# Dense layers of the DLRM tower software-pipelined one tile later across the PE, Vector and Scalar streams, with reworked semaphores

A Trainium2 kernel in raw Bass, reviewed for correctness before it was run.

## The reference

~~~python
import numpy as np
import jax
import jax.numpy as jnp
def _softmax(x, axis=-1):
    return jax.nn.softmax(x, axis=axis)
def _gelu(x):
    return jax.nn.gelu(x, approximate=True)
def _silu(x):
    return jax.nn.silu(x)
def _sigmoid(x):
    return jax.nn.sigmoid(x)
def _layernorm(x, axis=-1, eps=1e-05):
    m = jnp.mean(x, axis=axis, keepdims=True)
    v = jnp.var(x, axis=axis, keepdims=True)
    return (x - m) / jnp.sqrt(v + eps)
def _scatter_add(tgt, idx, src, axis=0):
    return tgt.at[idx].add(src)
def _segment_sum(src, seg, n):
    return jax.ops.segment_sum(src, seg, n)
kernel_name = 'mk_dlrm_tower_d1_rec_r8_ae9551'
def setup_inputs(seed: int=0):
    np.random.seed(seed)
    _w = jnp.asarray
    def _rec_inputs():
        import jax
        import jax.numpy as jnp
        _tk = jax.random.key(seed)
        dense_ctx = jax.random.normal(jax.random.fold_in(_tk, 190), (2048, 16), jnp.float32)
        ids = jnp.stack([jax.random.randint(jax.random.fold_in(_tk, 200 + f), (2048,), 0, v, jnp.int32) for f, v in enumerate([12500, 1000, 1250, 12500, 1250, 1250, 1000, 12500, 12500, 1250, 1250, 1250, 1250, 1250, 1250, 1250, 1250, 12500, 1000, 1250, 12500, 12500, 1250, 1000, 1000, 1000, 1250, 1250, 1000, 1250, 1250, 1000])], axis=1)
        tbl_0 = 0.05 * jax.random.normal(jax.random.fold_in(_tk, 500 + 0), (12500, 256), jnp.float32)
        tbl_1 = 0.05 * jax.random.normal(jax.random.fold_in(_tk, 500 + 1), (1000, 256), jnp.float32)
        tbl_2 = 0.05 * jax.random.normal(jax.random.fold_in(_tk, 500 + 2), (1250, 256), jnp.float32)
        tbl_3 = 0.05 * jax.random.normal(jax.random.fold_in(_tk, 500 + 3), (12500, 256), jnp.float32)
        tbl_4 = 0.05 * jax.random.normal(jax.random.fold_in(_tk, 500 + 4), (1250, 256), jnp.float32)
        tbl_5 = 0.05 * jax.random.normal(jax.random.fold_in(_tk, 500 + 5), (1250, 256), jnp.float32)
        tbl_6 = 0.05 * jax.random.normal(jax.random.fold_in(_tk, 500 + 6), (1000, 256), jnp.float32)
        tbl_7 = 0.05 * jax.random.normal(jax.random.fold_in(_tk, 500 + 7), (12500, 256), jnp.float32)
        tbl_8 = 0.05 * jax.random.normal(jax.random.fold_in(_tk, 500 + 8), (12500, 256), jnp.float32)
        tbl_9 = 0.05 * jax.random.normal(jax.random.fold_in(_tk, 500 + 9), (1250, 256), jnp.float32)
        tbl_10 = 0.05 * jax.random.normal(jax.random.fold_in(_tk, 500 + 10), (1250, 256), jnp.float32)
        tbl_11 = 0.05 * jax.random.normal(jax.random.fold_in(_tk, 500 + 11), (1250, 256), jnp.float32)
        tbl_12 = 0.05 * jax.random.normal(jax.random.fold_in(_tk, 500 + 12), (1250, 256), jnp.float32)
        tbl_13 = 0.05 * jax.random.normal(jax.random.fold_in(_tk, 500 + 13), (1250, 256), jnp.float32)
        tbl_14 = 0.05 * jax.random.normal(jax.random.fold_in(_tk, 500 + 14), (1250, 256), jnp.float32)
        tbl_15 = 0.05 * jax.random.normal(jax.random.fold_in(_tk, 500 + 15), (1250, 256), jnp.float32)
        tbl_16 = 0.05 * jax.random.normal(jax.random.fold_in(_tk, 500 + 16), (1250, 256), jnp.float32)
        tbl_17 = 0.05 * jax.random.normal(jax.random.fold_in(_tk, 500 + 17), (12500, 256), jnp.float32)
        tbl_18 = 0.05 * jax.random.normal(jax.random.fold_in(_tk, 500 + 18), (1000, 256), jnp.float32)
        tbl_19 = 0.05 * jax.random.normal(jax.random.fold_in(_tk, 500 + 19), (1250, 256), jnp.float32)
        tbl_20 = 0.05 * jax.random.normal(jax.random.fold_in(_tk, 500 + 20), (12500, 256), jnp.float32)
        tbl_21 = 0.05 * jax.random.normal(jax.random.fold_in(_tk, 500 + 21), (12500, 256), jnp.float32)
        tbl_22 = 0.05 * jax.random.normal(jax.random.fold_in(_tk, 500 + 22), (1250, 256), jnp.float32)
        tbl_23 = 0.05 * jax.random.normal(jax.random.fold_in(_tk, 500 + 23), (1000, 256), jnp.float32)
        tbl_24 = 0.05 * jax.random.normal(jax.random.fold_in(_tk, 500 + 24), (1000, 256), jnp.float32)
        tbl_25 = 0.05 * jax.random.normal(jax.random.fold_in(_tk, 500 + 25), (1000, 256), jnp.float32)
        tbl_26 = 0.05 * jax.random.normal(jax.random.fold_in(_tk, 500 + 26), (1250, 256), jnp.float32)
        tbl_27 = 0.05 * jax.random.normal(jax.random.fold_in(_tk, 500 + 27), (1250, 256), jnp.float32)
        tbl_28 = 0.05 * jax.random.normal(jax.random.fold_in(_tk, 500 + 28), (1000, 256), jnp.float32)
        tbl_29 = 0.05 * jax.random.normal(jax.random.fold_in(_tk, 500 + 29), (1250, 256), jnp.float32)
        tbl_30 = 0.05 * jax.random.normal(jax.random.fold_in(_tk, 500 + 30), (1250, 256), jnp.float32)
        tbl_31 = 0.05 * jax.random.normal(jax.random.fold_in(_tk, 500 + 31), (1000, 256), jnp.float32)
        _rk = jax.random.fold_in(_tk, 7)
        W_top1 = 0.0441942 * jax.random.normal(jax.random.fold_in(_tk, 801), (512, 512), jnp.float32)
        W_top2 = 0.0441942 * jax.random.normal(jax.random.fold_in(_tk, 802), (512, 256), jnp.float32)
        W_top3 = 0.0625 * jax.random.normal(jax.random.fold_in(_tk, 803), (256, 1), jnp.float32)
        b_top1 = jnp.zeros((512,), jnp.float32)
        b_top2 = jnp.zeros((256,), jnp.float32)
        return (dense_ctx, ids, tbl_0, tbl_1, tbl_2, tbl_3, tbl_4, tbl_5, tbl_6, tbl_7, tbl_8, tbl_9, tbl_10, tbl_11, tbl_12, tbl_13, tbl_14, tbl_15, tbl_16, tbl_17, tbl_18, tbl_19, tbl_20, tbl_21, tbl_22, tbl_23, tbl_24, tbl_25, tbl_26, tbl_27, tbl_28, tbl_29, tbl_30, tbl_31, W_top1, b_top1, W_top2, b_top2, W_top3)
    dense_ctx, ids, tbl_0, tbl_1, tbl_2, tbl_3, tbl_4, tbl_5, tbl_6, tbl_7, tbl_8, tbl_9, tbl_10, tbl_11, tbl_12, tbl_13, tbl_14, tbl_15, tbl_16, tbl_17, tbl_18, tbl_19, tbl_20, tbl_21, tbl_22, tbl_23, tbl_24, tbl_25, tbl_26, tbl_27, tbl_28, tbl_29, tbl_30, tbl_31, W_top1, b_top1, W_top2, b_top2, W_top3 = _rec_inputs()
    def _L0_rec_setup():
        import jax, jax.numpy as jnp
        import numpy as np
        B, N, D = (1024, 32, 256)
        key = jax.random.key(seed)
        x = jax.random.normal(key, (B, N, D), dtype=jnp.float32)
        return {'x': x}
    _L0_rec_all = _L0_rec_setup()
    _L0_rec_in = {k: v for k, v in _L0_rec_all.items() if k in ()}
    del _L0_rec_all
    return {'dense_ctx': dense_ctx, 'ids': ids, 'tbl_0': tbl_0, 'tbl_1': tbl_1, 'tbl_2': tbl_2, 'tbl_3': tbl_3, 'tbl_4': tbl_4, 'tbl_5': tbl_5, 'tbl_6': tbl_6, 'tbl_7': tbl_7, 'tbl_8': tbl_8, 'tbl_9': tbl_9, 'tbl_10': tbl_10, 'tbl_11': tbl_11, 'tbl_12': tbl_12, 'tbl_13': tbl_13, 'tbl_14': tbl_14, 'tbl_15': tbl_15, 'tbl_16': tbl_16, 'tbl_17': tbl_17, 'tbl_18': tbl_18, 'tbl_19': tbl_19, 'tbl_20': tbl_20, 'tbl_21': tbl_21, 'tbl_22': tbl_22, 'tbl_23': tbl_23, 'tbl_24': tbl_24, 'tbl_25': tbl_25, 'tbl_26': tbl_26, 'tbl_27': tbl_27, 'tbl_28': tbl_28, 'tbl_29': tbl_29, 'tbl_30': tbl_30, 'tbl_31': tbl_31, 'W_top1': W_top1, 'b_top1': b_top1, 'W_top2': W_top2, 'b_top2': b_top2, 'W_top3': W_top3}
def reference(dense_ctx, ids, tbl_0, tbl_1, tbl_2, tbl_3, tbl_4, tbl_5, tbl_6, tbl_7, tbl_8, tbl_9, tbl_10, tbl_11, tbl_12, tbl_13, tbl_14, tbl_15, tbl_16, tbl_17, tbl_18, tbl_19, tbl_20, tbl_21, tbl_22, tbl_23, tbl_24, tbl_25, tbl_26, tbl_27, tbl_28, tbl_29, tbl_30, tbl_31, W_top1, b_top1, W_top2, b_top2, W_top3):
    import jax
    import jax.numpy as jnp
    def _L0_rec_ref(x):
        import jax, jax.numpy as jnp
        import numpy as np
        B, N, D = (1024, 32, 256)
        b, n, d = x.shape
        iu, ju = jnp.triu_indices(n, k=1)
        dots = jnp.einsum('bnd,bmd->bnm', x, x)
        return dots[:, iu, ju]
    e = jnp.stack([tbl_0[ids[:, 0]], tbl_1[ids[:, 1]], tbl_2[ids[:, 2]], tbl_3[ids[:, 3]], tbl_4[ids[:, 4]], tbl_5[ids[:, 5]], tbl_6[ids[:, 6]], tbl_7[ids[:, 7]], tbl_8[ids[:, 8]], tbl_9[ids[:, 9]], tbl_10[ids[:, 10]], tbl_11[ids[:, 11]], tbl_12[ids[:, 12]], tbl_13[ids[:, 13]], tbl_14[ids[:, 14]], tbl_15[ids[:, 15]], tbl_16[ids[:, 16]], tbl_17[ids[:, 17]], tbl_18[ids[:, 18]], tbl_19[ids[:, 19]], tbl_20[ids[:, 20]], tbl_21[ids[:, 21]], tbl_22[ids[:, 22]], tbl_23[ids[:, 23]], tbl_24[ids[:, 24]], tbl_25[ids[:, 25]], tbl_26[ids[:, 26]], tbl_27[ids[:, 27]], tbl_28[ids[:, 28]], tbl_29[ids[:, 29]], tbl_30[ids[:, 30]], tbl_31[ids[:, 31]]], axis=1)
    z = _L0_rec_ref(e)
    z = z.reshape(z.shape[0], -1)
    h = jnp.concatenate([z, dense_ctx], axis=1)
    h = jnp.maximum(h @ W_top1 + b_top1, 0.0)
    h = jnp.maximum(h @ W_top2 + b_top2, 0.0)
    y = h @ W_top3
    return y
_drawn_inputs = setup_inputs
def setup_inputs(seed=0):
    import zlib
    import numpy as np
    out = dict(_drawn_inputs(seed))
    spreads = {'b_top1': (0.0, 0.1), 'b_top2': (0.0, 0.1)}
    factors = {}
    for name, (base, spread) in spreads.items():
        noise = np.random.default_rng([zlib.crc32(name.encode()), seed]).standard_normal(out[name].shape)
        drawn = base * np.exp(spread * noise) if base else spread * noise
        out[name] = jnp.asarray(drawn.astype(out[name].dtype))
    for name, factor in factors.items():
        out[name] = (out[name] * factor).astype(out[name].dtype)
    return out
~~~

## The kernel before

This version passed the check below.

~~~python
from contextlib import ExitStack
import concourse.bass as bass
from concourse import mybir
P = 128
F32 = mybir.dt.float32
U32 = mybir.dt.uint32
ALU = mybir.AluOpType
ACT = mybir.ActivationFunctionType
N_FEAT = 32
DEPTH = 256
HALVES = DEPTH // P
N_DENSE = 16
QUADS = P // 4
GROUP = 8
GROUPS = QUADS // GROUP
PAIRS = N_FEAT // 2
SLOTS = 8
K_TILES = 5
LATE = 24 * 16
CORNERS = LATE + 8 * 16
CORNER = 8 * 8
def pair_rows():
    def row(m, i):
        return i * (2 * N_FEAT - i - 1) // 2 + (m - i - 1) if i < m else -1
    rows = [row(m, i) for m in range(8, 32) for i in range(16)]
    rows += [row(m, i) for m in range(24, 32) for i in range(16, 32)]
    for corner in (0, 16):
        rows += [row(corner + m, corner + i) for m in range(8) for i in range(8)]
    n_pairs = N_FEAT * (N_FEAT - 1) // 2
    for c in range(N_DENSE):
        rows[CORNERS + CORNER * (c // 8) + c % 8] = n_pairs + c
    assert sorted(r for r in rows if r >= 0) == list(range(n_pairs + N_DENSE))
    return rows
def build(nc, ids, dense, tables, w1, b1, w2, b2, w3, y):
    batch = dense.shape[0]
    TILES = batch // P
    H1, H2 = w1.shape[2], w2.shape[1]
    M1, M2 = H1 // P, H2 // P
    with ExitStack() as ctx:
        def sb(name, shape, dt=F32):
            return ctx.enter_context(nc.sbuf_tensor(name, shape, dt))
        def ps(name, shape):
            return ctx.enter_context(nc.psum_tensor(name, shape, F32))
        def sem(name):
            return ctx.enter_context(nc.semaphore(name))
        ids_sb = [sb(f"ids_sb{k}", [P, N_FEAT], U32) for k in range(2)]
        X = sb("X", [P, N_FEAT, DEPTH])
        XT = [sb(f"XT{k}", [P, HALVES, P, N_FEAT]) for k in range(2)]
        Z = sb("Z", [P, N_FEAT, QUADS])
        T = sb("T", [P, N_FEAT, N_FEAT])
        C = sb("C", [P, K_TILES * P])
        TT = sb("TT", [P, K_TILES, P])
        h1 = sb("h1", [P, M1, P])
        h2 = sb("h2", [P, M2, P])
        y_sb = sb("y_sb", [1, batch])
        dense_sb = sb("dense_sb", [P, TILES, N_DENSE])
        w1_sb = sb("w1_sb", [P, K_TILES, H1])
        w2_sb = sb("w2_sb", [P, M1, H2])
        w3_sb = sb("w3_sb", [P, M2])
        b1_sb = sb("b1_sb", [P, M1])
        b2_sb = sb("b2_sb", [P, M2])
        ident = sb("ident", [P, P])
        xt_ps = [ps(f"xt_ps{k}", [P, 2, HALVES, P]) for k in range(2)]
        dots_ps = [ps(f"dots_ps{k}", [P, GROUP, P]) for k in range(2)]
        bank_a = ps("bank_a", [P, 4, P])
        bank_b = ps("bank_b", [P, 4, P])
        banks = [bank_a, bank_b]
        ids_landed = [sem(f"ids_landed{k}") for k in range(2)]
        gathered = [sem(f"gathered{f}") for f in range(N_FEAT)]
        dense_landed = sem("dense_landed")
        w1_landed = sem("w1_landed")
        w2_landed = sem("w2_landed")
        small_landed = sem("small_landed")
        ident_zeroed = sem("ident_zeroed")
        ident_ready = sem("ident_ready")
        ids_waited = sem("ids_waited")
        slots_waited = sem("slots_waited")
        turned = sem("turned")
        xt_by_dve = sem("xt_by_dve")
        xt_by_act = sem("xt_by_act")
        dots_done = sem("dots_done")
        z_by_dve = sem("z_by_dve")
        z_by_act = sem("z_by_act")
        z_turned = sem("z_turned")
        c_by_act = sem("c_by_act")
        c_turned = sem("c_turned")
        tt_by_dve = sem("tt_by_dve")
        tt_by_act = sem("tt_by_act")
        h1_summed = sem("h1_summed")
        h1_ready = sem("h1_ready")
        h2_summed = sem("h2_summed")
        h2_ready = sem("h2_ready")
        y_summed = sem("y_summed")
        y_ready = sem("y_ready")
        y_stored = sem("y_stored")
        y_q = y_sb[:, :].rearrange("o (t q j) -> o t j q", q=QUADS, j=4)
        ids_tiles = ids.bitcast(U32).rearrange("(t p) f -> t p f", p=P)
        block = ctx.enter_context(nc.Block())
        @block.sync
        def _(sp):
            def load_ids(t, k):
                sp.dma_start(ids_sb[k][:, :], ids_tiles[t]).then_inc(ids_landed[k], 16)
            load_ids(0, 0)
            load_ids(1, 1)
            dense_q = dense.rearrange("(t q j) c -> j q t c", j=4, q=QUADS)
            for j in range(4):
                sp.dma_start(dense_sb[32 * j:32 * j + 32, :, :], dense_q[j]).then_inc(dense_landed, 16)
            sp.dma_start(w1_sb[:, :, :], w1.rearrange("k p n -> p k n")).then_inc(w1_landed, 16)
            sp.dma_start(w2_sb[:, :, :], w2.rearrange("(k p) n -> p k n", p=P)).then_inc(w2_landed, 16)
            sp.dma_start(b1_sb[:, :], b1).then_inc(small_landed, 16)
            sp.dma_start(b2_sb[:, :], b2).then_inc(small_landed, 16)
            sp.dma_start(w3_sb[:, :], w3).then_inc(small_landed, 16)
            with sp.Fori(1, TILES // 2) as i:
                for k in range(2):
                    sp.wait_ge(turned, PAIRS * (2 * i + k - 1))
                    sp.dma_start(ids_sb[k][:, :], ids_tiles[2 * i + k]).then_inc(ids_landed[k], 16)
            sp.wait_ge(y_ready, TILES)
            sp.dma_start(y.rearrange("b o -> o b"), y_sb[:, :]).then_inc(y_stored, 16)
            sp.wait_ge(y_stored, 16)
        @block.gpsimd
        def _(pool):
            def gather_tile(t, k, first=False):
                pool.wait_ge(ids_landed[k], 8 * (t - k) + 16)
                pool.sem_inc(ids_waited, 1)
                for f in range(N_FEAT):
                    if not first and f % SLOTS == 0:
                        pool.wait_ge(turned, PAIRS * (t - 1) + (f + SLOTS) // 2)
                        pool.sem_inc(slots_waited, 1)
                    pool.indirect_dma_start(
                        X[:, f, :], None, tables[f], bass.IndirectOffsetOnAxis(ids_sb[k][:, f:f + 1], 0)
                    ).then_inc(gathered[f], 16)
            gather_tile(0, 0, first=True)
            pool.memset(ident[:, :], 0.0).then_inc(ident_zeroed, 1)
            pool.wait_ge(ident_zeroed, 1)
            pool.affine_select(out=ident[:, :], in_=ident[:, :], compare_op=ALU.not_equal, fill=1.0,
                               base=0, pattern=[[-1, P]], channel_multiplier=1).then_inc(ident_ready, 1)
            with pool.Fori(1, TILES // 2) as i:
                gather_tile(2 * i - 1, 1)
                gather_tile(2 * i, 0)
            gather_tile(TILES - 1, 1)
        @block.tensor
        def _(pe):
            def turn_pair(t, pair, first=False):
                if not (first and pair < 2):
                    pe.wait_ge((xt_by_dve, xt_by_act)[pair % 2], PAIRS // 2 * t + pair // 2)
                for e in range(2):
                    f = 2 * pair + e
                    pe.wait_ge(gathered[f], 16 * (t + 1))
                    for h in range(HALVES):
                        last = pe.transpose(xt_ps[pair % 2][:, e, h, :], X[:, f, h * P:(h + 1) * P], ident[:, :])
                last.then_inc(turned, 1)
            def dots_of(u, k, quad, first=False):
                if quad == 0:
                    pe.wait_ge(xt_by_dve, PAIRS // 2 * (u + 1))
                    pe.wait_ge(xt_by_act, PAIRS // 2 * (u + 1))
                g = quad // GROUP
                if quad % GROUP == 0 and not (first and g < 2):
                    pe.wait_ge(z_by_dve, GROUPS * u + g - 1)
                    pe.wait_ge(z_by_act, GROUPS * u + g - 1)
                for h in range(HALVES):
                    rows = XT[k][:, h, 4 * quad:4 * quad + 4, :].rearrange("p j f -> p (j f)")
                    last = pe.matmul(dots_ps[g % 2][:, quad % GROUP, :], rows, rows,
                                     start=(h == 0), stop=(h == HALVES - 1))
                if quad % GROUP == GROUP - 1:
                    last.then_inc(dots_done, 1)
            def layers(u, first=False):
                pe.wait_ge(c_by_act, u + 1)
                if not first:
                    pe.wait_ge(y_ready, u)
                for n in range(K_TILES):
                    out = bank_a[:, n, :] if n < 4 else bank_b[:, 0, :]
                    last = pe.transpose(out, C[:, n * P:(n + 1) * P], ident[:, :])
                last.then_inc(c_turned, 1)
                if first:
                    pe.wait_ge(w1_landed, 16)
                pe.wait_ge(tt_by_dve, u + 1)
                pe.wait_ge(tt_by_act, u + 1)
                for m in range(M1):
                    if m >= 2:
                        pe.wait_ge(h1_ready, M1 * u + m - 1)
                    for k in range(K_TILES):
                        last = pe.matmul(banks[m % 2][:, m, :], w1_sb[:, k, m * P:(m + 1) * P], TT[:, k, :],
                                         start=(k == 0), stop=(k == K_TILES - 1))
                    last.then_inc(h1_summed, 1)
                if first:
                    pe.wait_ge(w2_landed, 16)
                pe.wait_ge(h1_ready, M1 * (u + 1))
                for m in range(M2):
                    for k in range(M1):
                        last = pe.matmul(banks[m % 2][:, m, :], w2_sb[:, k, m * P:(m + 1) * P], h1[:, k, :],
                                         start=(k == 0), stop=(k == M1 - 1))
                    last.then_inc(h2_summed, 1)
                if first:
                    pe.wait_ge(small_landed, 48)
                pe.wait_ge(h2_ready, M2 * (u + 1))
                for k in range(M2):
                    last = pe.matmul(bank_a[0:1, 3, :], w3_sb[:, k:k + 1], h2[:, k, :],
                                     start=(k == 0), stop=(k == M2 - 1))
                last.then_inc(y_summed, 1)
            def tile_step(t, k, first=False):
                for pair in range(PAIRS):
                    turn_pair(t, pair)
                    dots_of(t - 1, k, 2 * pair, first)
                    dots_of(t - 1, k, 2 * pair + 1, first)
                layers(t - 1, first)
            pe.wait_ge(ident_ready, 1)
            for pair in range(PAIRS):
                turn_pair(0, pair, first=True)
            tile_step(1, 0, first=True)
            with pe.Fori(1, TILES // 2) as i:
                tile_step(2 * i, 1)
                tile_step(2 * i + 1, 0)
            for quad in range(QUADS):
                dots_of(TILES - 1, 1, quad)
            layers(TILES - 1)
        def copy_dots(engine_copy, g, j):
            lanes = slice(32 * j, 32 * j + 32)
            src = dots_ps[g % 2][lanes, :, 32 * j:32 * j + 32]
            dst = Z[lanes, :, g * GROUP:(g + 1) * GROUP].rearrange("p m q -> p q m")
            return engine_copy(dst, src)
        def copy_turned(engine_copy, k, pair):
            dst = XT[k][:, :, :, 2 * pair:2 * pair + 2].rearrange("p h b e -> p e h b")
            return engine_copy(dst, xt_ps[pair % 2][:, :, :, :])
        @block.vector
        def _(dve):
            def copy(dst, src):
                return dve.tensor_copy(dst, src)
            def even_pair(t, k, pair, early=False):
                dve.wait_ge(turned, PAIRS * t + pair + 1)
                if pair == 0 and not early:
                    dve.wait_ge(dots_done, GROUPS * (t - 1))
                copy_turned(copy, k, pair).then_inc(xt_by_dve, 1)
            def dots_group(u, g):
                dve.wait_ge(dots_done, GROUPS * u + g + 1)
                copy_dots(copy, g, 0)
                copy_dots(copy, g, 1).then_inc(z_by_dve, 1)
            def operand(u, first=False):
                dve.wait_ge(z_by_dve, GROUPS * (u + 1))
                dve.wait_ge(z_by_act, GROUPS * (u + 1))
                if not first:
                    dve.wait_ge(c_by_act, u)
                dve.transpose(T[:, :, :], Z[:, :, :]).then_inc(z_turned, 1)
                dve.wait_ge(c_turned, u + 1)
                dve.tensor_copy(TT[:, 0:4, :], bank_a[:, :, :]).then_inc(tt_by_dve, 1)
            def tile_step(t, k, early=False):
                for pair in range(0, PAIRS, 2):
                    even_pair(t, k, pair, early)
                    if pair % 4 == 2:
                        dots_group(t - 1, pair // 4)
                operand(t - 1, early)
            for pair in range(0, PAIRS, 2):
                even_pair(0, 0, pair, early=True)
            tile_step(1, 1, early=True)
            with dve.Fori(1, TILES // 2) as i:
                tile_step(2 * i, 0)
                tile_step(2 * i + 1, 1)
            for g in range(GROUPS):
                dots_group(TILES - 1, g)
            operand(TILES - 1)
        @block.scalar
        def _(act):
            def copy(dst, src):
                return act.activation(dst, src, ACT.Copy)
            def odd_pair(t, k, pair, early=False):
                act.wait_ge(turned, PAIRS * t + pair + 1)
                if pair == 1 and not early:
                    act.wait_ge(dots_done, GROUPS * (t - 1))
                copy_turned(copy, k, pair).then_inc(xt_by_act, 1)
            def dots_group(u, g, first=False):
                act.wait_ge(dots_done, GROUPS * u + g + 1)
                if g == 0 and not first:
                    act.wait_ge(z_turned, u)
                copy_dots(copy, g, 2)
                copy_dots(copy, g, 3).then_inc(z_by_act, 1)
            def layers(u, first=False):
                corners = C[:, CORNERS:].rearrange("p (a m i) -> p a m i", a=2, i=8)
                if first:
                    act.wait_ge(dense_landed, 64)
                else:
                    act.wait_ge(c_turned, u)
                copy(corners[:, :, 0, :], dense_sb[:, u, :].rearrange("p (a c) -> p a c", a=2))
                act.wait_ge(z_turned, u + 1)
                copy(C[:, 0:LATE].rearrange("p (m i) -> p m i", i=16), T[:, 8:32, 0:16])
                copy(C[:, LATE:CORNERS].rearrange("p (m i) -> p m i", i=16), T[:, 24:32, 16:32])
                copy(corners[:, 0, 1:8, :], T[:, 1:8, 0:8])
                copy(corners[:, 1, 1:8, :], T[:, 17:24, 16:24]).then_inc(c_by_act, 1)
                act.wait_ge(c_turned, u + 1)
                copy(TT[:, 4, :], bank_b[:, 0, :]).then_inc(tt_by_act, 1)
                if first:
                    act.wait_ge(small_landed, 48)
                for m in range(M1):
                    act.wait_ge(h1_summed, M1 * u + m + 1)
                    act.activation(h1[:, m, :], banks[m % 2][:, m, :], ACT.Relu, bias=b1_sb[:, m:m + 1]).then_inc(h1_ready, 1)
                for m in range(M2):
                    act.wait_ge(h2_summed, M2 * u + m + 1)
                    act.activation(h2[:, m, :], banks[m % 2][:, m, :], ACT.Relu, bias=b2_sb[:, m:m + 1]).then_inc(h2_ready, 1)
                act.wait_ge(y_summed, u + 1)
                copy(y_q[:, u, :, :], bank_a[0:1, 3, :].rearrange("o (j q) -> o j q", j=4)).then_inc(y_ready, 1)
            def tile_step(t, k, first=False):
                for pair in range(1, PAIRS, 2):
                    odd_pair(t, k, pair, first)
                    if pair % 4 == 3:
                        dots_group(t - 1, pair // 4, first)
                layers(t - 1, first)
            for pair in range(1, PAIRS, 2):
                odd_pair(0, 0, pair, early=True)
            tile_step(1, 1, first=True)
            with act.Fori(1, TILES // 2) as i:
                tile_step(2 * i, 0)
                tile_step(2 * i + 1, 1)
            for g in range(GROUPS):
                dots_group(TILES - 1, g)
            layers(TILES - 1)
def kernel(**inputs):
    import numpy as np
    import concourse.bacc as bacc
    from concourse.bass_utils import run_bass_kernel_spmd
    nc = bacc.Bacc("TRN2", target_bir_lowering=False, num_devices=1)
    arrays = {}
    def given(name, a):
        a = np.ascontiguousarray(a)
        arrays[name] = a
        return nc.dram_tensor(name, a.shape, mybir.dt.from_np(a.dtype), kind="ExternalInput").ap()
    w_top1 = np.asarray(inputs["W_top1"])
    w1 = np.zeros((K_TILES * P, w_top1.shape[1]), w_top1.dtype)
    rows = np.array(pair_rows())
    w1[rows >= 0] = w_top1[rows[rows >= 0]]
    ids = given("ids", inputs["ids"])
    dense = given("dense_ctx", inputs["dense_ctx"])
    tables = [given(f"tbl_{f}", inputs[f"tbl_{f}"]) for f in range(N_FEAT)]
    w1 = given("w1", w1.reshape(K_TILES, P, -1))
    b1 = given("b1", np.asarray(inputs["b_top1"]).reshape(-1, P).T)
    w2 = given("w2", inputs["W_top2"])
    b2 = given("b2", np.asarray(inputs["b_top2"]).reshape(-1, P).T)
    w3 = given("w3", np.asarray(inputs["W_top3"]).reshape(-1, P).T)
    y = nc.dram_tensor("y", (dense.shape[0], 1), F32, kind="ExternalOutput").ap()
    build(nc, ids, dense, tables, w1, b1, w2, b2, w3, y)
    result = run_bass_kernel_spmd(nc, [arrays], core_ids=[0])
    return result.results[0]["y"]
~~~

## The change

The dense layers of a tile used to run as one serial block at the end of each tile step, leaving the engines waiting on each other. This version spreads the layers of tile `t - 2` over the pairs of tile step `t`, so that their waits hide behind the transposes and dot products of tiles `t` and `t - 1`. Initial increments of `c_turned`, `c_by_act` and `banks_free` replace most first-trip special cases, so that tile 0's layers run inside the hardware loop. The identity is also built before the first gather.

~~~diff
--- before.py
+++ after.py
@@ -83,16 +83,16 @@
         z_by_act = sem("z_by_act")
         z_turned = sem("z_turned")
         c_by_act = sem("c_by_act")
         c_turned = sem("c_turned")
+        banks_free = sem("banks_free")
         tt_by_dve = sem("tt_by_dve")
         tt_by_act = sem("tt_by_act")
         h1_summed = sem("h1_summed")
         h1_ready = sem("h1_ready")
         h2_summed = sem("h2_summed")
         h2_ready = sem("h2_ready")
         y_summed = sem("y_summed")
-        y_ready = sem("y_ready")
         y_stored = sem("y_stored")
         y_q = y_sb[:, :].rearrange("o (t q j) -> o t j q", q=QUADS, j=4)
         ids_tiles = ids.bitcast(U32).rearrange("(t p) f -> t p f", p=P)
         block = ctx.enter_context(nc.Block())
@@ -113,9 +113,9 @@
             with sp.Fori(1, TILES // 2) as i:
                 for k in range(2):
                     sp.wait_ge(turned, PAIRS * (2 * i + k - 1))
                     sp.dma_start(ids_sb[k][:, :], ids_tiles[2 * i + k]).then_inc(ids_landed[k], 16)
-            sp.wait_ge(y_ready, TILES)
+            sp.wait_ge(banks_free, TILES + 1)
             sp.dma_start(y.rearrange("b o -> o b"), y_sb[:, :]).then_inc(y_stored, 16)
             sp.wait_ge(y_stored, 16)
         @block.gpsimd
         def _(pool):
@@ -128,13 +128,13 @@
                         pool.sem_inc(slots_waited, 1)
                     pool.indirect_dma_start(
                         X[:, f, :], None, tables[f], bass.IndirectOffsetOnAxis(ids_sb[k][:, f:f + 1], 0)
                     ).then_inc(gathered[f], 16)
-            gather_tile(0, 0, first=True)
             pool.memset(ident[:, :], 0.0).then_inc(ident_zeroed, 1)
             pool.wait_ge(ident_zeroed, 1)
             pool.affine_select(out=ident[:, :], in_=ident[:, :], compare_op=ALU.not_equal, fill=1.0,
                                base=0, pattern=[[-1, P]], channel_multiplier=1).then_inc(ident_ready, 1)
+            gather_tile(0, 0, first=True)
             with pool.Fori(1, TILES // 2) as i:
                 gather_tile(2 * i - 1, 1)
                 gather_tile(2 * i, 0)
             gather_tile(TILES - 1, 1)
@@ -162,58 +162,74 @@
                     last = pe.matmul(dots_ps[g % 2][:, quad % GROUP, :], rows, rows,
                                      start=(h == 0), stop=(h == HALVES - 1))
                 if quad % GROUP == GROUP - 1:
                     last.then_inc(dots_done, 1)
-            def layers(u, first=False):
-                pe.wait_ge(c_by_act, u + 1)
-                if not first:
-                    pe.wait_ge(y_ready, u)
+            def turn_c(u):
+                pe.wait_ge(c_by_act, u + 2)
+                pe.wait_ge(banks_free, u + 1)
                 for n in range(K_TILES):
                     out = bank_a[:, n, :] if n < 4 else bank_b[:, 0, :]
                     last = pe.transpose(out, C[:, n * P:(n + 1) * P], ident[:, :])
                 last.then_inc(c_turned, 1)
-                if first:
-                    pe.wait_ge(w1_landed, 16)
-                pe.wait_ge(tt_by_dve, u + 1)
-                pe.wait_ge(tt_by_act, u + 1)
-                for m in range(M1):
+            def layer1(u, chunks):
+                for m in chunks:
+                    if m == 0:
+                        pe.wait_ge(tt_by_dve, u + 1)
+                        pe.wait_ge(tt_by_act, u + 1)
                     if m >= 2:
                         pe.wait_ge(h1_ready, M1 * u + m - 1)
                     for k in range(K_TILES):
                         last = pe.matmul(banks[m % 2][:, m, :], w1_sb[:, k, m * P:(m + 1) * P], TT[:, k, :],
                                          start=(k == 0), stop=(k == K_TILES - 1))
                     last.then_inc(h1_summed, 1)
-                if first:
-                    pe.wait_ge(w2_landed, 16)
+            def layer2(u):
                 pe.wait_ge(h1_ready, M1 * (u + 1))
                 for m in range(M2):
                     for k in range(M1):
                         last = pe.matmul(banks[m % 2][:, m, :], w2_sb[:, k, m * P:(m + 1) * P], h1[:, k, :],
                                          start=(k == 0), stop=(k == M1 - 1))
                     last.then_inc(h2_summed, 1)
-                if first:
-                    pe.wait_ge(small_landed, 48)
+            def layer3(u):
                 pe.wait_ge(h2_ready, M2 * (u + 1))
                 for k in range(M2):
                     last = pe.matmul(bank_a[0:1, 3, :], w3_sb[:, k:k + 1], h2[:, k, :],
                                      start=(k == 0), stop=(k == M2 - 1))
                 last.then_inc(y_summed, 1)
-            def tile_step(t, k, first=False):
+            def layers_after(pair, u):
+                if pair == 4:
+                    turn_c(u)
+                if pair in (6, 7, 8, 9):
+                    layer1(u, [pair - 6])
+                if pair == 12:
+                    layer2(u)
+                if pair == 14:
+                    layer3(u)
+            def tile_step(t, k, layered=True):
                 for pair in range(PAIRS):
                     turn_pair(t, pair)
-                    dots_of(t - 1, k, 2 * pair, first)
-                    dots_of(t - 1, k, 2 * pair + 1, first)
-                layers(t - 1, first)
+                    dots_of(t - 1, k, 2 * pair, not layered)
+                    dots_of(t - 1, k, 2 * pair + 1, not layered)
+                    if layered:
+                        layers_after(pair, t - 2)
+            pe.sem_inc(c_turned, 1)
             pe.wait_ge(ident_ready, 1)
             for pair in range(PAIRS):
                 turn_pair(0, pair, first=True)
-            tile_step(1, 0, first=True)
+            tile_step(1, 0, layered=False)
+            pe.wait_ge(w1_landed, 16)
+            pe.wait_ge(w2_landed, 16)
+            pe.wait_ge(small_landed, 48)
             with pe.Fori(1, TILES // 2) as i:
                 tile_step(2 * i, 1)
                 tile_step(2 * i + 1, 0)
-            for quad in range(QUADS):
-                dots_of(TILES - 1, 1, quad)
-            layers(TILES - 1)
+            for pair in range(PAIRS):
+                dots_of(TILES - 1, 1, 2 * pair)
+                dots_of(TILES - 1, 1, 2 * pair + 1)
+                layers_after(pair, TILES - 2)
+            turn_c(TILES - 1)
+            layer1(TILES - 1, range(M1))
+            layer2(TILES - 1)
+            layer3(TILES - 1)
         def copy_dots(engine_copy, g, j):
             lanes = slice(32 * j, 32 * j + 32)
             src = dots_ps[g % 2][lanes, :, 32 * j:32 * j + 32]
             dst = Z[lanes, :, g * GROUP:(g + 1) * GROUP].rearrange("p m q -> p q m")
@@ -229,34 +245,43 @@
                 dve.wait_ge(turned, PAIRS * t + pair + 1)
                 if pair == 0 and not early:
                     dve.wait_ge(dots_done, GROUPS * (t - 1))
                 copy_turned(copy, k, pair).then_inc(xt_by_dve, 1)
-            def dots_group(u, g):
+            def dots_group(u, g, first=False):
                 dve.wait_ge(dots_done, GROUPS * u + g + 1)
+                if g == 0 and not first:
+                    dve.wait_ge(z_turned, u)
                 copy_dots(copy, g, 0)
                 copy_dots(copy, g, 1).then_inc(z_by_dve, 1)
-            def operand(u, first=False):
+            def turn_z(u):
                 dve.wait_ge(z_by_dve, GROUPS * (u + 1))
                 dve.wait_ge(z_by_act, GROUPS * (u + 1))
-                if not first:
-                    dve.wait_ge(c_by_act, u)
+                dve.wait_ge(c_by_act, u + 1)
                 dve.transpose(T[:, :, :], Z[:, :, :]).then_inc(z_turned, 1)
-                dve.wait_ge(c_turned, u + 1)
+            def operand(u):
+                dve.wait_ge(c_turned, u + 2)
                 dve.tensor_copy(TT[:, 0:4, :], bank_a[:, :, :]).then_inc(tt_by_dve, 1)
-            def tile_step(t, k, early=False):
+            def tile_step(t, k, layered=True):
                 for pair in range(0, PAIRS, 2):
-                    even_pair(t, k, pair, early)
+                    even_pair(t, k, pair, not layered)
+                    if layered and pair == 0:
+                        turn_z(t - 2)
+                    if layered and pair == 4:
+                        operand(t - 2)
                     if pair % 4 == 2:
-                        dots_group(t - 1, pair // 4)
-                operand(t - 1, early)
+                        dots_group(t - 1, pair // 4, not layered)
             for pair in range(0, PAIRS, 2):
                 even_pair(0, 0, pair, early=True)
-            tile_step(1, 1, early=True)
+            tile_step(1, 1, layered=False)
             with dve.Fori(1, TILES // 2) as i:
                 tile_step(2 * i, 0)
                 tile_step(2 * i + 1, 1)
-            for g in range(GROUPS):
+            turn_z(TILES - 2)
+            dots_group(TILES - 1, 0)
+            operand(TILES - 2)
+            for g in range(1, GROUPS):
                 dots_group(TILES - 1, g)
+            turn_z(TILES - 1)
             operand(TILES - 1)
         @block.scalar
         def _(act):
             def copy(dst, src):
@@ -271,47 +296,72 @@
                 if g == 0 and not first:
                     act.wait_ge(z_turned, u)
                 copy_dots(copy, g, 2)
                 copy_dots(copy, g, 3).then_inc(z_by_act, 1)
-            def layers(u, first=False):
+            def pick(u):
                 corners = C[:, CORNERS:].rearrange("p (a m i) -> p a m i", a=2, i=8)
-                if first:
-                    act.wait_ge(dense_landed, 64)
-                else:
-                    act.wait_ge(c_turned, u)
+                act.wait_ge(c_turned, u + 1)
                 copy(corners[:, :, 0, :], dense_sb[:, u, :].rearrange("p (a c) -> p a c", a=2))
                 act.wait_ge(z_turned, u + 1)
                 copy(C[:, 0:LATE].rearrange("p (m i) -> p m i", i=16), T[:, 8:32, 0:16])
                 copy(C[:, LATE:CORNERS].rearrange("p (m i) -> p m i", i=16), T[:, 24:32, 16:32])
                 copy(corners[:, 0, 1:8, :], T[:, 1:8, 0:8])
                 copy(corners[:, 1, 1:8, :], T[:, 17:24, 16:24]).then_inc(c_by_act, 1)
-                act.wait_ge(c_turned, u + 1)
+            def operand(u):
+                act.wait_ge(c_turned, u + 2)
                 copy(TT[:, 4, :], bank_b[:, 0, :]).then_inc(tt_by_act, 1)
-                if first:
-                    act.wait_ge(small_landed, 48)
-                for m in range(M1):
+            def relu1(u, chunks):
+                for m in chunks:
                     act.wait_ge(h1_summed, M1 * u + m + 1)
                     act.activation(h1[:, m, :], banks[m % 2][:, m, :], ACT.Relu, bias=b1_sb[:, m:m + 1]).then_inc(h1_ready, 1)
+            def relu2(u):
                 for m in range(M2):
                     act.wait_ge(h2_summed, M2 * u + m + 1)
                     act.activation(h2[:, m, :], banks[m % 2][:, m, :], ACT.Relu, bias=b2_sb[:, m:m + 1]).then_inc(h2_ready, 1)
+            def out(u):
                 act.wait_ge(y_summed, u + 1)
-                copy(y_q[:, u, :, :], bank_a[0:1, 3, :].rearrange("o (j q) -> o j q", j=4)).then_inc(y_ready, 1)
-            def tile_step(t, k, first=False):
+                copy(y_q[:, u, :, :], bank_a[0:1, 3, :].rearrange("o (j q) -> o j q", j=4)).then_inc(banks_free, 1)
+            def layers_after(pair, u):
+                if pair == 1:
+                    pick(u)
+                if pair == 5:
+                    operand(u)
+                if pair == 7:
+                    relu1(u, [0])
+                if pair == 9:
+                    relu1(u, [1, 2])
+                if pair == 11:
+                    relu1(u, [3])
+                if pair == 13:
+                    relu2(u)
+                if pair == 15:
+                    out(u)
+            def tile_step(t, k, layered=True):
                 for pair in range(1, PAIRS, 2):
-                    odd_pair(t, k, pair, first)
+                    odd_pair(t, k, pair, not layered)
+                    if layered:
+                        layers_after(pair, t - 2)
                     if pair % 4 == 3:
-                        dots_group(t - 1, pair // 4, first)
-                layers(t - 1, first)
+                        dots_group(t - 1, pair // 4, not layered)
+            act.sem_inc(banks_free, 1)
+            act.sem_inc(c_by_act, 1)
             for pair in range(1, PAIRS, 2):
                 odd_pair(0, 0, pair, early=True)
-            tile_step(1, 1, first=True)
+            tile_step(1, 1, layered=False)
+            act.wait_ge(dense_landed, 64)
+            act.wait_ge(small_landed, 48)
             with act.Fori(1, TILES // 2) as i:
                 tile_step(2 * i, 0)
                 tile_step(2 * i + 1, 1)
-            for g in range(GROUPS):
-                dots_group(TILES - 1, g)
-            layers(TILES - 1)
+            for pair in range(1, PAIRS, 2):
+                layers_after(pair, TILES - 2)
+                if pair % 4 == 3:
+                    dots_group(TILES - 1, pair // 4)
+            pick(TILES - 1)
+            operand(TILES - 1)
+            relu1(TILES - 1, range(M1))
+            relu2(TILES - 1)
+            out(TILES - 1)
 def kernel(**inputs):
     import numpy as np
     import concourse.bacc as bacc
     from concourse.bass_utils import run_bass_kernel_spmd
~~~

## The check

The check is the build for the chip, then a run in the instruction-level simulator with its race detector on. The run must end, and the outputs must be finite and agree with the reference within bounds. The ways it can end:

A. it passes
B. a data race: two accesses to the same memory (SBUF, PSUM or DRAM) that nothing orders, a PSUM bank conflict among them
C. a semaphore race: a wait that different increments can meet, or an increment or clear that is not ordered with a wait and can change what the wait sees
D. deadlock or hang: instructions wait on each other for ever, whether the build finds the cycle, the simulator stops, or the run times out
E. NaN or inf turns up in an output or on the way
F. wrong values: finite, but they differ from the reference by more than the check allows
G. a read of memory that was never written or still holds another tile's data, or an access out of bounds
H. the build refuses the kernel: no space, an operand or instruction that the hardware rules do not allow, or a check of the builder such as low-precision accumulation
I. the chip stops the program with an error

## The review, before the run

Sizes: `TILES` = 16, `PAIRS` = 16, `GROUPS` = 4, `M1` = 4, `M2` = 2. The loops run i = 1..7, so t = 2..15 and the layered tile u = t-2 runs 0..13. Tiles 14 and 15 are handled in the tails.

**Seeded semaphores.** Each has one incrementing engine.
- `c_turned` is 1 after `pe.sem_inc` and u+2 after `turn_c(u)`. `pick(u)` waits u+1, so `turn_c(u-1)` has finished reading C. Both `operand(u)` functions wait u+2.
- `c_by_act` is u+2 after `pick(u)`. `turn_c(u)` waits u+2. `turn_z(u)` waits u+1, so `pick(u-1)` has finished with T.
- `banks_free` is u+2 after `out(u)`. `turn_c(u)` waits u+1, so `out(u-1)` is done. SP waits `TILES + 1` = 17 = 1 + 16.
- No seed can satisfy a later wait early. For example, `turn_c(0)` needs `c_by_act` 2, which only `pick(0)` gives.

**PSUM.** `xt_ps` takes 2 banks, `dots_ps` 4, and `bank_a` and `bank_b` 2, making 8 in total.
- Layer 1 chunk 0 waits `tt_by_dve` and `tt_by_act`, so both bank reads are finished, including for chunk 1 in `bank_b`.
- Chunk 2 waits `h1_ready` 4u+1 (relu 0) and chunk 3 waits 4u+2 (relu 1).
- `layer2` waits all four relus and `layer3` waits both of layer 2. The next `turn_c` waits `banks_free`.
- Each accumulation group is emitted whole inside one call. The interleaved transposes and dots go to other banks, so no `start` clears an open group.
- `dots_ps` and `xt_ps` keep their old waits. DVE and ACT still read different quadrants of `dots_ps`.

**SBUF reuse.**
- Z: the new `dve.wait_ge(z_turned, u)` and ACT's matching wait hold group 0 of tile u until `turn_z(u-1)` is done. This is needed now that the transpose runs in the next step.
- TT: it is rewritten only after `turn_c(u)`, which follows `layer1(u-1)` in PE order.
- h1 and h2: the relus wait for sums that PE issues after the previous tile's reads.
- XT: `dots_done >= 4(t-1)` covers tile t-2, the last user of the same buffer.
- Weights, biases and dense: their waits now sit before the loops, ahead of first use. The counts are 64 for dense and 48 for the three small loads.
- The gather and ids waits are unchanged. Building `ident` first adds no dependency on the ids.

**Deadlock, the place that deserves the least trust.** Walking one step t:
- PE pair 4 `turn_c` needs `pick` at ACT pair 1, which needs `turn_z` at DVE pair 0. That in turn needs only step t-1 work on ACT and DVE.
- PE pair 6 needs DVE `operand` at pair 4 and ACT `operand` at pair 5. The latter first copies turned pair 5, which PE has already issued.
- PE pair 8 chunk 2 needs relu 0 at ACT pair 7.
- PE pair 9 chunk 3 needs relu 1 at ACT pair 9. ACT first waits for turned pair 9, which PE issues earlier in the same pair. Relu 2, in the same ACT call, needs PE pair 8.
- PE pair 12 needs relu 3 at ACT pair 11, and PE pair 14 needs `relu2` at ACT pair 13. `out` at ACT pair 15 needs PE pair 14.
- The dots copies at DVE pairs 2, 6, 10, 14 and ACT pairs 3, 7, 11, 15 need PE pairs 3, 7, 11, 15. Each comes after the engine's own `xt` copy, so PE can advance. PE's `z_by_*` waits lag two groups.

There is no cycle.

**Tail.** DVE copies group 0 of tile 15 before `operand(TILES - 2)`. PE pair 4 needs `z_by_*` >= 60, already complete from tile 14, and pair 8 needs 61, which group 0 supplies. `turn_z(15)` waits 64 and `c_by_act` 16 from `pick(14)`. `turn_c(15)` waits 17 and `banks_free` 16 from `out(14)`. All are reached.

**Indices and numerics.** The dynamic `dense_sb[:, u, :]` and `y_q[:, u, :, :]` stay in 0..13, with literal 14 and 15 in the tails. Every column of C is written before `turn_c(0)`. The arithmetic is unchanged fp32. No reference to `y_ready` remains.

Chances: A 88%, B 4%, C 2%, D 3%, E 0.5%, F 1%, G 0.5%, H 0.8%, I 0.2%.

Forecast: A

## The result

The version passed the check.

## An earlier try

An earlier version of this change failed with a data race:

~~~text
RaceCondition: Single-core race (core 0)
WRITE(Z) without proper synchronization with prior op READ(Z) which is DVE instruction #26, but this WRITE is only synchronized with DVE instructions through #25.
Prior Instruction I-1622 : DVE StreamTranspose wait:S[c_by_act]>=R[DVE_tmp_1613] out=[dt.float32@T_set:[[1024, 128], [1, 1024]]] in=[dt.float32@Z_set:[[1024, 128], [1, 1024]]]  update:S[z_turned]++1
Current Instruction I-1630 : DVE TensorCopy wait:S[dots_done]>=R[DVE_tmp_1627] out=[dt.float32@Z_set:[[1024, 32], [1, 8], [32, 32]]] in=[dt.float32@dots_ps0_set:[[1024, 32], [128, 8], [1, 32]]] 
~~~

From that version to this one:

~~~diff
--- before.py
+++ after.py
@@ -246,8 +246,10 @@
                 if pair == 0 and not early:
                     dve.wait_ge(dots_done, GROUPS * (t - 1))
                 copy_turned(copy, k, pair).then_inc(xt_by_dve, 1)
-            def dots_group(u, g):
+            def dots_group(u, g, first=False):
                 dve.wait_ge(dots_done, GROUPS * u + g + 1)
+                if g == 0 and not first:
+                    dve.wait_ge(z_turned, u)
                 copy_dots(copy, g, 0)
                 copy_dots(copy, g, 1).then_inc(z_by_dve, 1)
             def turn_z(u):
@@ -266,7 +268,7 @@
                     if layered and pair == 4:
                         operand(t - 2)
                     if pair % 4 == 2:
-                        dots_group(t - 1, pair // 4)
+                        dots_group(t - 1, pair // 4, not layered)
             for pair in range(0, PAIRS, 2):
                 even_pair(0, 0, pair, early=True)
             tile_step(1, 1, layered=False)
~~~

## Why

**Z, the place that broke before.** `turn_z` reads all of Z with `dve.transpose(T[:, :, :], Z[:, :, :])`. `dots_group` then overwrites Z on the same engine. The earlier try had nothing between them that waits for the transpose to finish, and the race detector stopped it. The only code added since is the first-tile flag and `dve.wait_ge(z_turned, u)`, so that line decides the outcome.

The numbers in the report fit the code. Counting Vector copies and transposes from 1:
- The tile 0 prologue has 8 copies.
- `tile_step(1, 1, layered=False)` has 8 more, plus 4 groups of 2, making 24.
- In step t = 2, number 25 is the pair 0 copy and number 26 is `turn_z(0)`.

The writer waits on `dots_done`. PE raises that for group 0 at pair 3. By then PE has waited on `xt_by_dve` only up to the pair 0 copy, through `turn_pair` of pair 2. So the writer knows the Vector engine is finished through 25 but not 26. That is what the message says.

In the kernel before, `operand` issued the transpose and then waited `dve.wait_ge(c_turned, u + 1)`. That count came by way of ACT's `act.wait_ge(z_turned, u + 1)`, so it proved the transpose done before the next copy into Z. The pipelined form leaves that wait in `operand` at pair 4, after group 0 at pair 2. Groups 1 to 3 come after it in code, so only group 0 was exposed.

**The count of the added wait.** `turn_z(u)` brings `z_turned` to u + 1. Step t copies tile t - 1, and `z_turned, u` with u = t - 1 is met by `turn_z(t - 2)` at pair 0 of the same step. A wait for u + 1 would need `turn_z(t - 1)`, which stands after the waiter in the same stream, so the Vector engine would stall for ever (not run). ACT already had the matching wait, so its half of Z was covered.

**T and C.** `turn_z(u)` waits `c_by_act, u + 1`, which is the seed plus the picks through `pick(u - 1)`, so ACT has finished reading the old T. `pick(u)` waits `c_turned, u + 1`, so PE has finished reading the old C. `turn_c(u)` waits `c_by_act, u + 2`. With u + 1 there, the seed alone would have met the first wait, and PE could have read C before it was written (not run). Each seeded semaphore has one incrementing engine. Each seed precedes that engine's data work, so it claims no completion.

**bank_a and bank_b.** `turn_c(u)` waits `banks_free, u + 1`, so `out(u - 1)` and the ACT reads before it are done. Chunk 0 waits both `tt_by_dve` and `tt_by_act`. Chunks 2 and 3 wait for the relu of the same bank's earlier chunk. Calling `layer1` one chunk at a time keeps these waits, because they sit inside the chunk loop. No accumulation group is split between calls.

**Progress.** In step t the producers stand early enough:
- `turn_z` is at pair 0, `pick` at pair 1, `turn_c` at pair 4.
- The operand copies are at pairs 4 and 5, and `layer1` starts at PE pair 6.
- Relus 0, 1 and 2, and 3 are at ACT pairs 7, 9 and 11, and `layer2` is at PE pair 12.
- `relu2` is at ACT pair 13, `layer3` at PE pair 14, and `out` at ACT pair 15.

`relu1(u, [1, 2])` at ACT pair 9 is the tight spot. PE's chunk 3, also at pair 9, needs relu 1, and relu 2 needs only PE's chunk 2 at pair 8. Putting chunk 3 into the same ACT call would not by itself close a cycle, because relu 1 comes first (not run).

**Not settled.** The evidence is one pass and one earlier failure. None of the other waits was removed in a run, so their necessity rests on reading. No timing is shown, so whether the pipelining helps is open.

## On a chip

The pass shows no chip timing, and nothing shown tells whether the earlier try's unordered write would have corrupted Z on silicon. Vector and ACT may drain `dots_ps` at the same time because they read different 32-partition quadrants, which the Trainium skill page "PSUM — Partial Sum Buffer" reports as clean on trn2. This kernel itself was not shown on a chip.

## The review in hindsight

The forecast was right. The step that decided it is the Z entry: "the new `dve.wait_ge(z_turned, u)` and ACT's matching wait hold group 0 of tile u until `turn_z(u-1)` is done." The earlier try, which lacked that wait on the Vector engine, raced at that place.

The reason given there is loose: "This is needed now that the transpose runs in the next step." A transpose in the next step would still be covered if a wait proving it done stood before the next copy into Z. What exposed it is that `dve.wait_ge(c_turned, ...)` used to follow the transpose directly and now sits at pair 4, behind the group 0 copy at pair 2. Following what `dots_done` proves shows why the wait is needed: PE at pair 3 has waited for the Vector engine no further than its pair 0 copy.

The review gave least trust to deadlock. Its pair-by-pair walk holds and the run ended, but the earlier try had tripped at Z.

## What to carry to other kernels

When a serial block is split and spread over a pipeline, list every wait that moved and ask which other accesses it was ordering in passing. A wait placed for one buffer may have been the only proof that an earlier read of another buffer was finished. Do this for two instructions on one engine as well: the race detector rejected a write after a read on the Vector engine with only program order between them. For semaphores given a starting increment, recount every wait against the seed.
